# A change to a kernel

A Trainium2 kernel in raw Bass. Each change is traced through the code before it is run; then its result is given, and at the end why.

## The inputs

From the reference program:

~~~python
kernel_name = 'mk_xattn_seq_d4_seqx_r2_28bf42'
~~~

The reference program's inputs, by name, type and shape:

~~~text
x: float32 [4, 1024, 512]
ctx_2048: float32 [4, 64, 1024]
mask_S_fk1: float32 [1024]
mask_S_fk0: float32 [1024]
L0_xattn_wq: float32 [512, 512]
L0_xattn_wk: float32 [1024, 128]
L0_xattn_wv: float32 [1024, 128]
L0_xattn_wo: float32 [512, 512]
L0_xattn_norm_w: float32 [512]
L1_xattn_Wq: float32 [512, 1024]
L1_xattn_Wk: float32 [1024, 1024]
L1_xattn_Wv: float32 [1024, 1024]
L1_xattn_Wo: float32 [1024, 512]
L1_xattn_bo: float32 [512]
L1_xattn_token_indices_A: int32 [2]
L1_xattn_token_indices_B: int32 [2]
L2_xattn_wq: float32 [512, 512]
L2_xattn_wk: float32 [1024, 128]
L2_xattn_wv: float32 [1024, 128]
L2_xattn_wo: float32 [512, 512]
L2_xattn_norm_w: float32 [512]
L3_xattn_Wq: float32 [512, 1024]
L3_xattn_Wk: float32 [1024, 1024]
L3_xattn_Wv: float32 [1024, 1024]
L3_xattn_Wo: float32 [1024, 512]
L3_xattn_bo: float32 [512]
L3_xattn_token_indices_A: int32 [2]
L3_xattn_token_indices_B: int32 [2]
~~~

## The kernel

This version passes the check below. Parts that the changes do not touch are left out, as marked.

~~~python
from contextlib import ExitStack
import numpy as np
import concourse.bass as bass
from concourse import mybir
F32 = mybir.dt.float32
F32R = mybir.dt.float32r
I32 = mybir.dt.int32
ALU = mybir.AluOpType
ACT = mybir.ActivationFunctionType
AX_X = mybir.AxisListType.X
P = 128
BATCH = 4
TOKENS = 1024
D = 512
DC = D // P
KEYS = 64
CTX = 1024
CC = CTX // P
HEADS = 16
KVH = 4
HD_G = D // HEADS
HK = HEADS * KEYS
KC = HK // P
BLK = 512
NBLK = TOKENS // BLK
TT = BLK // P
HALF = 512
HH = HALF // KEYS
STEPS = 8
PAIRS = 2
ITS = PAIRS * BATCH
G_SCALE = float(np.float32(1.0) / np.sqrt(np.float32(HD_G)))
M_SCALE = 0.125
SUPPRESS = 20.0
EPS = 1e-5
AUX = TT * NBLK * KEYS + DC
def bass_cross_attention_stack(nc, xT, ctxT, wkvM, wkvG, wqG, woG, wqM, woM, normw, bo, masks, idx, xs):
    ctx = ExitStack()
    with ctx:
        def sb(name, shape, dt=F32):
            return ctx.enter_context(nc.sbuf_tensor(name, shape, dt))
        def sem(name):
            return ctx.enter_context(nc.semaphore(name))
        sFM = nc.dram_tensor("s_fm", (PAIRS, KC, DC, P, BATCH, P), F32, kind="Internal").ap()
        sFN = nc.dram_tensor("s_fn", (PAIRS, KC, BATCH // 2, 2, P, D), F32, kind="Internal").ap()
        sKG = nc.dram_tensor("s_kg", (PAIRS, P, 2, BATCH, KEYS), F32, kind="Internal").ap()
        sVG = nc.dram_tensor("s_vg", (PAIRS, BATCH, KEYS, P), F32, kind="Internal").ap()
        sAux = nc.dram_tensor("s_aux", (PAIRS, P, AUX), F32, kind="Internal").ap()
# ... lines 49 to 52 left out
        X = [sb(f"x{b}", [P, DC, BLK]) for b in range(NBLK)]
# ... lines 54 to 62 left out
        wqo = sb("wqo", [P, 2, DC, D], F32R)
        wraw = sb("wraw", [P, DC, D])
        ring = sb("ring", [P, 4, BLK])
        spare = sb("spare", [P, BLK])
        aux = sb("aux", [P, AUX])
# ... lines 68 to 80 left out
        def bank(name):
            return ctx.enter_context(nc.psum_tensor(name, [P, 512], F32))
        OB = [bank(f"OB{c}") for c in range(4)]
        TB = bank("TB")
        MX = bank("MX")
        SB = [bank(f"SB{i}") for i in range(2)]
        FB = [OB[2], OB[3], TB, MX]
        names = ("cx_hi cx_lo w_hi w_lo made taken g_hi kv_hi f_hi f_lo folded ev_a ev_d "
                 "ld_w ws_scaled ws_hi ws_lo c_in c_norm "
                 "c_made c_f c_eq c_m1 c_m2 c_m3 c_both c_sel c_scale bias_a bias_b aux_st zero idented ld_vg "
                 "ld_kg ld_x0 ld_x1 ld_aux stored0 stored1 scores copied biased maxed evac shifted "
                 "exped hsummed summed normed trans prodd pt_hi pt_lo mixed ot_hi ot_lo outd xnew xb_hi xb_lo_p xb_lo_d "
                 "qchunk qd q_hi q_lo x_hi x_lo x_sq rmsd sq_added powd invd fold_hi fa_lo fb_lo").split()
        S = {n: sem("s_" + n) for n in names}
        w_in = [sem(f"s_w_in{i}") for i in range(4)]
        f_in = [sem(f"s_f_in{i}") for i in range(4)]
        f_st = [sem(f"s_f_st{i}") for i in range(6)]
        wg_in = [sem(f"s_wg_in{i}") for i in range(4)]
        cx_in = [sem(f"s_cx_in{i}") for i in range(2)]
        g_st = [sem(f"s_g_st{i}") for i in range(PAIRS)]
        ld_ring = [sem(f"s_ld_ring{i}") for i in range(4)]
        block = ctx.enter_context(nc.Block())
        cx = prob[0][:, 0:2, :].rearrange("p a (b n) -> p (a b) n", n=BATCH * KEYS)
        w32 = [prob[1][:, s, :].rearrange("p (c m) -> p c m", c=CC) for s in range(4)]
        wG = X[0][:, :, :].rearrange("p a n -> p (a n)").rearrange("p (s c m) -> p s c m", s=2, c=CC)
        cxhl = xhl[:, :, :, :].rearrange("p s a (b n) -> p s (a b) n", n=BATCH * KEYS)
        flatN = foldN[:, :, :, :].rearrange("p s c n -> p (s c n)")
        whl = [flatN[:, i * 2048:(i + 1) * 2048].rearrange("p (s c m) -> p s c m", s=2, c=CC) for i in range(4)]
        f32 = [X[1][:, i, :] for i in range(4)]
        fhl = [pT[:, i, :, :] for i in range(2)]
        kv = [foldM[:, :, i, 0:BATCH * KEYS] for i in range(2)]
        stK = [xqhl[:, lp, 0, :].rearrange("p (s n) -> p s n", s=2) for lp in range(PAIRS)]
        stV = [pF[:, lp, 0:2 * P].rearrange("p (h n) -> p h n", h=2) for lp in range(PAIRS)]
        kG4 = kG[:, :, :].rearrange("p s (j n) -> p s j n", j=KVH)
        cst = sqsum[:, 0:64]
        idxi = small[:, 56:64].bitcast(I32)
        GROUP = 3
        MASKED = 2 * PAIRS * KC
        AFTER = 3
        EARLY = MASKED - STEPS
        ALL = PAIRS * GROUP + MASKED
        def g_step(lp, i):
            return i if lp == 0 else GROUP + (AFTER + i + 1) + i
        def m_step(n):
            return GROUP + n + min(max(n - AFTER, 0), GROUP)
        lower = prob[0][:, 0:2, :].rearrange("p a (o n) -> p (a o) n", n=BLK)
        upper = prob[0][:, 2:4, :].rearrange("p a (o n) -> p (a o) n", n=BLK)
        STAGES = (ring, lower, upper, X[0], wraw, X[1])
        HOME = ((0, 2, 4, 0, 2, 4, 0, 2) + (3, 1, 2) * 5 + (3,)
                + (4, 3, 4, 3, 4, 3, 5, 3))
        def staged(n):
            return STAGES[HOME[n]]
        def uses(n):
            return HOME[:n].count(HOME[n])
        def stores(home):
            return HOME.count(home)
        def own(n, i, r):
            if n // KC % 2 == 0:
                flat = staged(n)[:, 2 * i:2 * i + 2, :].rearrange("p o (b h k) -> p (o b) h k", b=BATCH, h=2)
                return flat[:, :, r, :], FB[2 * i + r][:, :].rearrange("p (ob k) -> p ob k", k=KEYS)
            return staged(n)[:, 2 * i + r, :], FB[2 * i + r][:, :]
        def t_bank(ph, t):
            return MX if t % 2 else TB
        def kg_part(it, r):
            src = sKG[it // BATCH].rearrange("(j d) s b k -> b d s j k", d=HD_G)[it % BATCH]
            return kG4[32 * r:32 * r + 32, :, :, KEYS * r:KEYS * (r + 1)].bitcast(F32), src
        def fold_part(i, part):
            if i < 8:
                return foldM[:, part, i % 4, (i // 4) * HALF:(i // 4 + 1) * HALF]
            return foldN[:, part, i - 8, :]
        @block.sync
        def _(sp):
            for h in range(2):
                sp.dma_start(cx[:, 4 * h:4 * h + 4], ctxT[:, 4 * h:4 * h + 4]).then_inc(cx_in[h], 16)
                sp.dma_start(wG[:, 0, 4 * h:4 * h + 4], wkvG[0, 0, :, 4 * h:4 * h + 4]).then_inc(wg_in[h], 16)
            for h in range(2):
                sp.dma_start(wG[:, 1, 4 * h:4 * h + 4], wkvG[0, 1, :, 4 * h:4 * h + 4]).then_inc(wg_in[2 + h], 16)
            def w_load(n):
                if n >= 4:
                    sp.wait_ge(S["w_lo"], n - 3)
                sp.dma_start(w32[n % 4], wkvM[n]).then_inc(w_in[n % 4], 16)
            def f_load(n):
                if n >= 4:
                    sp.wait_ge(S["f_lo"], n - 3)
                src = (wqM if n // KC % 2 == 0 else woM)[n // (2 * KC), n % KC]
                sp.dma_start(f32[n % 4], src).then_inc(f_in[n % 4], 16)
            def f_store(n):
                lp, t = n // (2 * KC), n % KC
                for i in range(2):
                    sp.wait_ge(S["ev_a"], 2 * n + i + 1)
                    sp.wait_ge(S["ev_d"], 2 * n + i + 1)
                    if n // KC % 2 == 0:
                        dst = sFM[lp, t, 2 * i:2 * i + 2].rearrange("o p b n -> p o (b n)")
                    else:
                        dst = sFN[lp, t, i].rearrange("r p d -> p r d")
                    sp.dma_start(dst, staged(n)[:, 2 * i:2 * i + 2, :]).then_inc(f_st[HOME[n]], 16)
            def g_store(lp, i):
                sp.wait_ge(S["taken"], g_step(lp, i) + 1)
                if i == 0:
                    sp.dma_start(sKG[lp].rearrange("p s b k -> p s (b k)"), stK[lp].bitcast(F32)).then_inc(g_st[lp], 16)
                else:
                    sp.dma_start(sVG[lp, 2 * (i - 1):2 * i].rearrange("b k n -> (b k) n"),
                                 stV[lp][:, i - 1]).then_inc(g_st[lp], 16)
            def kg_load(it):
                for r in range(4):
                    sp.dma_start(*kg_part(it, r)).then_inc(S["ld_kg"], 16)
            def vg_load(it):
                for a in range(2):
                    sp.dma_start(vG[64 * a:64 * a + 64, :], sVG[it // BATCH, it % BATCH]).then_inc(S["ld_vg"], 16)
            for n in range(4):
                w_load(n)
                if n < 2:
                    f_load(n)
            sp.dma_start(cst[:, 16:24], normw).then_inc(S["c_in"], 16)
            sp.dma_start(idxi[:, 0:4], idx[0].partition_broadcast(P)).then_inc(S["c_in"], 16)
            sp.dma_start(idxi[:, 4:8], idx[1].partition_broadcast(P)).then_inc(S["c_in"], 16)
            sp.dma_start(cst[:, 0:16], masks).then_inc(S["c_in"], 16)
            sp.dma_start(cst[:, 24:32], bo).then_inc(S["c_in"], 16)
            for n in range(4, MASKED + 9):
                if n < MASKED:
                    w_load(n)
                if n == 5:
                    for i in range(GROUP):
                        g_store(0, i)
                    for i in range(2):
                        for h in range(2):
                            sp.dma_start(wG[:, i, 4 * h:4 * h + 4], wkvG[1, i, :, 4 * h:4 * h + 4]).then_inc(wg_in[2 * i + h], 16)
                    f_load(2)
                    f_load(3)
                if 0 <= n - 12 < GROUP:
                    g_store(1, n - 12)
                if n >= 9:
                    f_store(n - 9)
                if n - 9 == MASKED - 3:
                    sp.wait_ge(f_st[4], 32 * stores(4))
                    sp.wait_ge(S["ws_lo"], DC)
                    sp.dma_start(wraw[:, :, :], woG[0]).then_inc(S["ld_w"], 16)
                    sp.wait_ge(g_st[0], 3 * 16)
                    vg_load(0)
                if 4 <= n - 3 < MASKED:
                    f_load(n - 3)
                if n == 16:
                    sp.wait_ge(f_st[4], 32 * 2)
                    sp.dma_start(wraw[:, :, :], wqG[0]).then_inc(S["ld_w"], 16)
                if n == 20:
                    sp.wait_ge(f_st[0], 32 * stores(0))
                if 20 <= n < 20 + DC:
                    sp.dma_start(ring[:, n - 20, :], xT[0, 0, :, n - 20, :]).then_inc(ld_ring[n - 20], 16)
                if n == MASKED:
                    for c in range(DC):
                        sp.wait_ge(S["x_lo"], c + 1)
                        sp.wait_ge(S["x_sq"], c + 1)
                        sp.dma_start(ring[:, c, :], xT[0, 1, :, c, :]).then_inc(ld_ring[c], 16)
            sp.wait_ge(f_st[3], 32 * stores(3))
            sp.dma_start(X[0][:, :, :], xT[0, 0]).then_inc(S["ld_x0"], 16)
            def body(it, lp, first, last):
                b = it - BATCH * lp
                nxt = (it + 1) // BATCH
                def x_of(blk):
                    return xs[it, blk] if lp else xT[it, blk]
                def ring_load(slot, src, *waits):
                    for name, count in waits:
                        sp.wait_ge(S[name], count)
                    sp.dma_start(ring[:, slot, :], src).then_inc(ld_ring[slot], 16)
                def half(hf, c):
                    return sFM[lp, 4 * hf:4 * hf + 4, c, :, b, :].rearrange("t p n -> p t n")
                def half_load(hf, c, *waits):
                    for name, count in waits:
                        sp.wait_ge(S[name], count)
                    sp.dma_start(ring[:, c, :].rearrange("p (t n) -> p t n", t=4), half(hf, c)).then_inc(ld_ring[c], 16)
                if not first:
                    sp.wait_ge(S["scores"], 32 * it - 16)
                    kg_load(it)
                    for c in range(DC):
                        ring_load(c, x_of(0)[:, c, :], ("fb_lo", 12 * it + c - 3))
                    vg_load(it)
                    sp.wait_ge(S["ws_lo"], 8 * it + 4)
                    sp.dma_start(wraw[:, :, :], woG[lp]).then_inc(S["ld_w"], 16)
                    for c in range(DC):
                        half_load(0, c, ("x_lo", 8 * it + c + 1), ("x_sq", 8 * it + c + 1))
# ... lines 261 to 272 left out
                if first:
                    sp.wait_ge(f_st[5], 32 * stores(5))
                else:
                    sp.wait_ge(S["stored1"], 16 * it)
# ... lines 277 to 282 left out
                if not last:
                    sp.wait_ge(S["ws_lo"], 8 * it + 8)
                    sp.dma_start(wraw[:, :, :], wqG[nxt]).then_inc(S["ld_w"], 16)
                for t in range(KC):
                    sp.wait_ge(S["fb_lo"], 12 * it + t + 1)
                    for r in range(2):
                        sp.dma_start(ring[64 * r:64 * r + 64, t % 4, :],
                                     sFN[lp, t, b // 2, r, 64 * (b % 2):64 * (b % 2) + 64, :]).then_inc(ld_ring[t % 4], 16)
            for it in range(ITS):
                body(it, it // BATCH, it == 0, it == ITS - 1)
# ... lines 293 to 295 left out
        def _(pe):
            def three(out, a_hi, a_lo, b_hi, b_lo, start, stop):
                pe.matmul(out, a_hi, b_hi, start=start, stop=False)
                pe.matmul(out, a_hi, b_lo, start=False, stop=False)
                return pe.matmul(out, a_lo, b_hi, start=False, stop=stop)
            pe.wait_ge(cx_in[0], 16)
            def g_made(lp, i):
                step = g_step(lp, i)
                if step >= 2:
                    pe.wait_ge(S["taken"], step - 1)
                for c in range(CC):
                    if i < 2 and c % 4 == 0:
# ... lines 308 to 316 left out
                last.then_inc(S["made"], 1)
            def m_made(n):
                step = m_step(n)
                pe.wait_ge(S["taken"], step - 1)
                if n == 0:
                    pe.wait_ge(S["cx_lo"], 2)
                if n == EARLY:
                    pe.wait_ge(S["q_lo"], 4)
                pe.wait_ge(S["w_lo"], n + 1)
                for c in range(CC):
                    last = three(OB[step % 2][:, 0:BATCH * KEYS], whl[n % 4][:, 0, c, :], whl[n % 4][:, 1, c, :],
                                 cxhl[:, 0, c, :], cxhl[:, 1, c, :], c == 0, c == CC - 1)
                last.then_inc(S["made"], 1)
            def folding(n):
                pe.wait_ge(S["taken"], m_step(n) + 1)
                pe.wait_ge(S["f_lo"], n + 1)
                w, x = fhl[n % 2], kv[n % 2]
                parts = ((0, 0), (0, 1), (1, 0))
                for i in range(2):
                    if n > 0:
                        pe.wait_ge(S["ev_a"], 2 * n + i - 1)
                        pe.wait_ge(S["ev_d"], 2 * n + i - 1)
                    for a in range(2 if n // KC % 2 == 0 else 1):
                        for m, (p, q) in enumerate(parts):
                            for r in range(2):
                                rows = slice(64 * r, 64 * r + 64)
                                if n // KC % 2 == 0:
                                    cut = slice((2 * i + a) * P, (2 * i + a + 1) * P)
                                    last = pe.matmul(FB[2 * i + r][:, 256 * a:256 * a + 256], w[rows, p, cut], x[rows, q, :],
                                                     start=(m == 0), stop=(m == 2))
                                else:
                                    last = pe.matmul(FB[2 * i + r][:, :], x[rows, p, i * P:(i + 1) * P], w[rows, q, :],
                                                     start=(m == 0), stop=(m == 2))
                    last.then_inc(S["folded"], 1)
            for i in range(GROUP):
                g_made(0, i)
            for n in range(EARLY):
                m_made(n)
                if n > 0:
                    folding(n - 1)
                if 0 <= n - AFTER < GROUP:
                    g_made(1, n - AFTER)
            folding(EARLY - 1)
            pe.wait_ge(S["idented"], 4)
            def q_bound(it, ph, first):
                k = 4 * it + ph
                a = 2 * it + ph
                for c in range(DC):
                    if ph == 1 and c in (1, 2):
                        transposes(it, 1, 2 * c - 2, first)
                        transposes(it, 1, 2 * c - 1, first)
                    elif ph == 1 and c == DC - 1:
                        mixing(it, 1, 0)
                    elif c == DC - 1 and not first:
                        transposes(it, 0, 0, first)
                        transposes(it, 0, 1, first)
                    if ph == 0:
                        pe.wait_ge(S["ws_lo"], 8 * it + c + 1)
                    pe.wait_ge(S["x_lo"], 4 * a + c + 1)
                    for j in range(4):
                        if c == 0 and first:
                            if j == 0:
                                pe.wait_ge(S["taken"], ALL if ph else ALL - STEPS)
                            elif j == 2:
                                pe.wait_ge(S["ev_a"], (2 * MASKED if ph else 2 * EARLY) - 1)
                            elif j == 3:
                                pe.wait_ge(S["ev_d"], (2 * MASKED if ph else 2 * EARLY) - 1)
                        elif c == 0:
                            pe.wait_ge(S["xnew"], 4 * (k - 2) + j + 1)
                        last = three(OB[j][:, :], wqo[:, 0, c, j * P:(j + 1) * P], wqo[:, 1, c, j * P:(j + 1) * P],
                                     xqhl[:, 0, c % 2, :], xqhl[:, 1, c % 2, :], c == 0, c == DC - 1)
                        if c == DC - 1:
                            last.then_inc(S["qd"], 1)
                    if c < DC - 1:
                        last.then_inc(S["qchunk"], 1)
                pe.wait_ge(S["sq_added"], 3 * a + 3)
                if ph == 1:
                    pe.wait_ge(S["copied"], 16 * it + 8)
                elif not first:
                    pe.wait_ge(S["biased"], 16 * it)
                for tt in range(TT):
                    last = pe.matmul(SB[1][:, tt:tt + 1], sqsum[:, tt * P:(tt + 1) * P], ones, start=True, stop=True)
                last.then_inc(S["qchunk"], 1)
            def transposes(it, ph, t, first, tail=False):
                k = 4 * it + ph
                pr = prob[(ph - 1) % 2]
                pe.wait_ge(S["normed"], 8 * (k - 1) + 4 * (t // 4) + 4)
                if first and ph == 1 and t < 2:
                    pe.wait_ge(S["ev_d" if t else "ev_a"], 2 * MASKED)
                elif ph == 0:
                    pe.wait_ge(S["pt_lo"], 16 * it - 8 + max(t - 1, 0))
# ... lines 408 to 421 left out
            def open_out(it, ph, c, tail=False):
                k = 4 * it + ph
                if ph < 2 and not tail:
                    pe.wait_ge(S["q_lo"], 4 * (2 * it + ph) + c + 1)
                else:
                    pe.wait_ge(S["xnew"], 4 * (k - 2) + c + 1)
# ... lines 428 to 440 left out
            def mixing(it, ph, m):
                k = 4 * it + ph
                pe.wait_ge(S["pt_hi"], 8 * (k - 1) + 4 * m + 4)
                if m == 0:
                    pe.wait_ge(S["ld_vg"], 32 * (it + 1))
                for i in range(4):
                    for a in range(2):
                        rows = slice(64 * a, 64 * a + 64)
                        g = 2 * m + a
                        last = pe.matmul(t_bank(ph, a)[32 * i:32 * i + 32, :], vG[rows, g * HD_G:(g + 1) * HD_G], pF[rows, i, :],
                                         start=True, stop=True)
                last.then_inc(S["mixed"], 1)
            def out_part(it, ph, j, part):
                a = 2 * it + ph - 1
                pe.wait_ge(S["ot_lo"], 4 * a + j + 1)
                if ph == 1 and part == 0:
                    pe.wait_ge(S["ws_lo"], 8 * it + 4 + j + 1)
                for c in (2 * part, 2 * part + 1):
                    if j == 0:
                        open_out(it, ph, c)
                    last = three(OB[c][:, :], wqo[:, 0, j, c * P:(c + 1) * P], wqo[:, 1, j, c * P:(c + 1) * P],
                                 oT[:, 0, j % 2, :], oT[:, 1, j % 2, :], j == 0, j == 3)
                    if j == 3:
                        last.then_inc(S["outd"], 1)
            def scores(it, ph, u, first):
                k = 4 * it + ph
                hf, tt = u // 4, u % 4
                if u >= 2 and ph < 2:
                    pe.wait_ge(S["copied"], 16 * it + 8 * ph + u - 1)
                elif u >= 2:
                    pe.wait_ge(S["biased"], 16 * it + 8 * (ph - 2) + u - 1)
                elif u == 1 and ph < 2:
                    pe.wait_ge(S["rmsd"], 2 * it + ph + 1)
                elif ph == 0 and not first:
                    pe.wait_ge(S["biased"], 16 * it - 1)
                elif ph in (1, 2):
                    pe.wait_ge(S["copied"], 16 * it + 8 * ph - 1 + u)
                elif ph == 3:
                    pe.wait_ge(S["biased"], 16 * it + 7 + u)
                out = SB[u % 2]
                tok = slice(tt * P, (tt + 1) * P)
                if ph < 2:
                    a = 2 * it + ph
                    if u == 0:
                        pe.wait_ge(S["ld_kg"], 64 * (it + 1))
                    for i in range(2):
                        j = 2 * hf + i
                        if tt == 0:
                            pe.wait_ge(S["q_lo"], 4 * a + j + 1)
                        last = three(out[:, i * 256:(i + 1) * 256], qT[:, 0, j, tok], qT[:, 1, j, tok],
                                     kG[:, 0, j * 256:(j + 1) * 256], kG[:, 1, j * 256:(j + 1) * 256], True, True)
                else:
                    e = 2 * it + ph - 2
                    for c in range(DC):
                        if u == 0:
                            if c == 2:
                                pe.wait_ge(S["xb_lo_d"], e + 1)
                            else:
                                pe.wait_ge(S["xb_lo_p"], 3 * e + min(c, 2) + 1)
                            pe.wait_ge(S["fa_lo"], 4 * it + c + 1)
                        if u == 4:
                            pe.wait_ge(S["fb_lo"], 12 * it + c + 1)
                        last = three(out[:, :], xhl[:, 0, c, tok], xhl[:, 1, c, tok],
                                     foldM[:, 0, c, hf * HALF:(hf + 1) * HALF], foldM[:, 1, c, hf * HALF:(hf + 1) * HALF],
                                     c == 0, c == DC - 1)
                last.then_inc(S["scores"], 1)
            def grouped_first(it):
                for u in range(STEPS):
                    scores(it, 0, u, True)
                    m_made(EARLY + u)
                    if u > 0:
                        folding(EARLY + u - 1)
                folding(MASKED - 1)
            def grouped_masked(it, tail=False):
                for u in range(STEPS):
                    if u % 2 == 0 and u > 0:
                        transposes(it, 0, u, False, tail)
                        transposes(it, 0, u + 1, False, tail)
                    if u > 0:
                        product(it, 0, u - 1, False, tail)
                    if not tail:
                        scores(it, 0, u, False)
                product(it, 0, KC - 1, False, tail)
            def grouped_grouped(it, first):
                scores(it, 1, 0, first)
                transposes(it, 1, 4, first)
                transposes(it, 1, 5, first)
                scores(it, 1, 1, first)
                out_part(it, 1, 0, 0)
                scores(it, 1, 2, first)
                transposes(it, 1, 6, first)
                transposes(it, 1, 7, first)
                out_part(it, 1, 0, 1)
                scores(it, 1, 3, first)
                out_part(it, 1, 1, 0)
                scores(it, 1, 4, first)
                out_part(it, 1, 1, 1)
                mixing(it, 1, 1)
# ... lines 539 to 585 left out
            def body(it, first):
                q_bound(it, 0, first)
                if first:
                    grouped_first(it)
                else:
                    grouped_masked(it)
                q_bound(it, 1, first)
                grouped_grouped(it, first)
                masked_grouped(it, first)
                masked_masked(it, first)
# ... lines 596 to 600 left out
        def _(act):
            def w_hi(n):
                act.wait_ge(w_in[n % 4], 16 * (n // 4 + 1))
                if n >= 4:
                    act.wait_ge(S["made"], m_step(n - 4) + 1)
                act.activation(whl[n % 4][:, 0], w32[n % 4], ACT.Copy).then_inc(S["w_hi"], 1)
            def f_hi(n):
                act.wait_ge(f_in[n % 4], 16 * (n // 4 + 1))
                if n >= 2:
                    act.wait_ge(S["folded"], 2 * (n - 1))
                act.activation(fhl[n % 2][:, 0, :], f32[n % 4], ACT.Copy).then_inc(S["f_hi"], 1)
            def kv_hi(n):
                act.wait_ge(S["made"], m_step(n) + 1)
                if n >= 2:
                    act.wait_ge(S["folded"], 2 * (n - 1))
                act.activation(kv[n % 2][:, 0, :], OB[m_step(n) % 2][:, 0:BATCH * KEYS], ACT.Copy).then_inc(S["kv_hi"], 1)
            def taken_out(n):
                for i in range(2):
                    act.wait_ge(S["folded"], 2 * n + i + 1)
                    if uses(n) and i == 0:
                        act.wait_ge(f_st[HOME[n]], 32 * uses(n))
                    if n == EARLY and i == 0:
                        act.wait_ge(S["ws_lo"], DC)
                    if HOME[n] == 5 and i == 0:
                        act.wait_ge(S["f_lo"], MASKED)
                    to, out = own(n, i, 0)
                    act.activation(to, out, ACT.Copy).then_inc(S["ev_a"], 1)
            def x_hi(it, ph, c, first):
                a = 2 * it + ph
                act.wait_ge(ld_ring[c], 16 * (8 * it + (ph + 1 if first else 2 * ph + 1)))
                if not (first and ph == 0 and c < 2):
                    act.wait_ge(S["qchunk"], 4 * a + c - 1)
                act.activation(xqhl[:, 0, c % 2, :], ring[:, c, :], ACT.Copy).then_inc(S["x_hi"], 1)
                if c >= 2:
                    act.wait_ge(S["sq_added"], 3 * a + 1)
                elif not (first and ph == 0):
                    act.wait_ge(S["sq_added"], 3 * a - 1 + c)
                act.activation(xsq[:, c % 2, :], ring[:, c, :], ACT.Square).then_inc(S["x_sq"], 1)
            def ws_hi(it, i):
                c = i % DC
                if i < DC:
                    act.wait_ge(S["ws_scaled"], 4 * it + c + 1)
                else:
                    if c == 0:
                        act.wait_ge(S["ld_w"], 32 * (it + 1))
                    if c < DC - 1:
                        act.wait_ge(S["qchunk"], 4 * (2 * it + 1) + c + 1)
                act.activation(wqo[:, 0, c, :], wraw[:, c, :], ACT.Copy).then_inc(S["ws_hi"], 1)
            def g_hi(lp):
                step = g_step(lp, 0)
                act.wait_ge(S["made"], step + 1)
                act.activation(stK[lp][:, 0], OB[step % 2][:, 0:BATCH * KEYS], ACT.Copy).then_inc(S["g_hi"], 1)
            for h in range(2):
                act.wait_ge(cx_in[h], 16)
                act.activation(cxhl[:, 0, 4 * h:4 * h + 4, :], cx[:, 4 * h:4 * h + 4, :], ACT.Copy).then_inc(S["cx_hi"], 1)
            for n in range(2):
                w_hi(n)
            g_hi(0)
            for n in range(2, 4):
                w_hi(n)
            f_hi(0)
            for n in range(EARLY):
                kv_hi(n)
                if n == AFTER:
                    g_hi(1)
                w_hi(n + 4)
                if n > 0:
                    taken_out(n - 1)
                f_hi(n + 1)
                if 17 <= n < 17 + DC:
                    ws_hi(0, n - 17)
                if 12 <= n < 16:
                    if n == 12:
                        act.wait_ge(S["zero"], 1)
                        act.wait_ge(g_st[0], 3 * 16)
                    act.dma_start(*kg_part(0, n - 12)).then_inc(S["ld_kg"], 16)
                if n == 20:
                    for i in range(PAIRS):
                        act.wait_ge(g_st[i], 3 * 16)
                    act.wait_ge(S["bias_b"], PAIRS)
                    x_hi(0, 0, 0, True)
                    x_hi(0, 0, 1, True)
            taken_out(EARLY - 1)
            def exp(it, ph, u):
                if ph < 2:
                    act.wait_ge(S["evac"], 8 * (2 * it + ph) + u + 1)
                else:
                    act.wait_ge(S["shifted"], 8 * (2 * it + ph - 2) + u + 1)
                own = prob[ph % 2][:, u % 4, (u // 4) * HALF:(u // 4 + 1) * HALF]
                if ph < 2:
                    if u == 0:
                        act.wait_ge(S["invd"], 2 * it + ph + 1)
                    act.activation(own, own, ACT.Exp, scale=inv[ph][:, u % 4:u % 4 + 1]).then_inc(S["exped"], 1)
                else:
                    act.activation(own, own, ACT.Exp).then_inc(S["exped"], 1)
            def q_hi(a):
                for j in range(4):
                    act.wait_ge(S["qd"], 4 * a + j + 1)
                    act.activation(qT[:, 0, j, :], OB[j][:, :], ACT.Copy).then_inc(S["q_hi"], 1)
            def copied(it, ph, u):
                act.wait_ge(S["scores"], 8 * (4 * it + ph) + u + 1)
                own = prob[ph][:, u % 4, (u // 4) * HALF:(u // 4 + 1) * HALF]
                act.activation(own.rearrange("p (i a k) -> p a i k", a=2, k=KEYS),
                               SB[u % 2][:, :].rearrange("p (a i k) -> p a i k", a=2, k=KEYS), ACT.Copy).then_inc(S["copied"], 1)
            def pt_hi(it, ph, t):
                act.wait_ge(S["trans"], 8 * (4 * it + ph - 1) + t + 1)
                if ph in (0, 3) and t in (3, 5, 7):
                    act.wait_ge(S["prodd"], 3 * (2 * it - (ph == 0)) + t // 2)
                to = pT[:, t % 2, 0, :] if ph in (0, 3) else pF[:, t % 4, :]
                act.activation(to, t_bank(ph, t)[:, :], ACT.Copy).then_inc(S["pt_hi"], 1)
            def ot_hi(a, j):
                act.wait_ge(S["mixed"], 2 * a + j // 2 + 1)
                act.activation(oT[:, 0, j % 2, :], t_bank(1, j)[:, :], ACT.Copy).then_inc(S["ot_hi"], 1)
            def part_hi(it, i, first):
                if i < 4:
                    act.wait_ge(ld_ring[i % 4], 16 * (8 * it + (3 if first else 2)))
                else:
                    act.wait_ge(ld_ring[i % 4], 16 * (8 * it + 2 * (1 + i // 4)))
                act.activation(fold_part(i, 0), ring[:, i % 4, :], ACT.Copy).then_inc(S["fold_hi"], 1)
            def xb_hi(it, ph, chunks=range(DC)):
                k = 4 * it + ph
                for c in chunks:
                    act.wait_ge(S["xnew"], 4 * (k - 1) + c + 1)
                    act.activation(xhl[:, 0, c, :], X[ph - 1][:, c, :], ACT.Copy).then_inc(S["xb_hi"], 1)
            def store(it, blk):
                act.wait_ge(S["xnew"], 16 * it + 4 * (3 + blk))
                act.dma_start(xs[it + BATCH, blk], X[blk][:, :, :]).then_inc(S[f"stored{blk}"], 16)
            def body(it, first, last):
                if not first:
                    x_hi(it, 0, 0, first)
                    x_hi(it, 0, 1, first)
                    exp(it - 1, 3, STEPS - 2)
                x_hi(it, 0, 2, first)
                if not first:
                    exp(it - 1, 3, STEPS - 1)
                x_hi(it, 0, 3, first)
                if not first:
                    pt_hi(it, 0, 0)
                    pt_hi(it, 0, 1)
                q_hi(2 * it)
                for u in range(STEPS):
                    if not first and u >= 2:
                        pt_hi(it, 0, u)
                    if not first and u == 1:
                        store(it - 1, 0)
                    if u == 6:
                        x_hi(it, 1, 0, first)
                        x_hi(it, 1, 1, first)
                    if first and u == 0:
                        act.wait_ge(f_st[1], 32 * stores(1))
                        act.wait_ge(f_st[2], 32 * stores(2))
                    copied(it, 0, u)
                    if u > 0:
                        exp(it, 0, u - 1)
                    if not first and u < 4:
                        part_hi(it, u, first)
                    if first:
                        kv_hi(EARLY + u)
                        if EARLY + u + 4 < MASKED:
                            w_hi(EARLY + u + 4)
                        if u > 0:
                            taken_out(EARLY + u - 1)
                        if EARLY + u + 1 < MASKED:
                            f_hi(EARLY + u + 1)
                exp(it, 0, STEPS - 1)
                if first:
                    taken_out(MASKED - 1)
                x_hi(it, 1, 2, first)
                pt_hi(it, 1, 0)
                pt_hi(it, 1, 1)
                ws_hi(it, DC)
                x_hi(it, 1, 3, first)
                pt_hi(it, 1, 2)
                pt_hi(it, 1, 3)
                ws_hi(it, DC + 1)
                ws_hi(it, DC + 2)
                if not first:
                    store(it - 1, 1)
                ot_hi(2 * it, 0)
                ot_hi(2 * it, 1)
                q_hi(2 * it + 1)
                copied(it, 1, 0)
                pt_hi(it, 1, 4)
                pt_hi(it, 1, 5)
                copied(it, 1, 1)
                ws_hi(it, DC + 3)
                exp(it, 1, 0)
                for u in range(2, STEPS):
                    if u == 5:
                        ot_hi(2 * it, 2)
# ... lines 791 to 833 left out
                for s in range(1, STEPS):
# ... lines 835 to 838 left out
                    if 2 <= s < 2 + DC and not last:
                        ws_hi(it + 1, s - 2)
                    if s >= 2:
                        exp(it, 3, s - 2)
# ... lines 843 to 855 left out
        def _(dve):
            def lo_part(out, psum, hi):
                return dve.tensor_tensor(out, psum, hi.bitcast(F32), ALU.subtract)
            dve.memset(gscale, G_SCALE).then_inc(S["idented"], 1)
            dve.memset(ones, 1.0).then_inc(S["idented"], 1)
            dve.memset(small[:, 12:16], -0.5).then_inc(S["idented"], 1)
            dve.memset(kG[:, :, :].bitcast(F32), 0.0).then_inc(S["zero"], 1)
            def w_lo(n):
                dve.wait_ge(S["w_hi"], n + 1)
                lo_part(whl[n % 4][:, 1], w32[n % 4], whl[n % 4][:, 0]).then_inc(S["w_lo"], 1)
            def f_lo(n):
                dve.wait_ge(S["f_hi"], n + 1)
                lo_part(fhl[n % 2][:, 1, :], f32[n % 4], fhl[n % 2][:, 0, :]).then_inc(S["f_lo"], 1)
            def g_out(lp, i):
                bank = OB[g_step(lp, i) % 2]
                if i == 0:
                    dve.wait_ge(S["g_hi"], lp + 1)
                    lo_part(stK[lp][:, 1], bank[:, 0:BATCH * KEYS], stK[lp][:, 0]).then_inc(S["taken"], 1)
                else:
                    dve.wait_ge(S["made"], g_step(lp, i) + 1)
                    dve.tensor_copy(stV[lp][:, i - 1], bank[:, 0:P]).then_inc(S["taken"], 1)
            def kv_lo(n):
                dve.wait_ge(S["kv_hi"], n + 1)
                lo_part(kv[n % 2][:, 1, :], OB[m_step(n) % 2][:, 0:BATCH * KEYS], kv[n % 2][:, 0, :]).then_inc(S["taken"], 1)
            def taken_out(n):
                for i in range(2):
                    dve.wait_ge(S["folded"], 2 * n + i + 1)
                    if uses(n) and i == 0:
                        dve.wait_ge(f_st[HOME[n]], 32 * uses(n))
                    if n == EARLY and i == 0:
                        dve.wait_ge(S["ws_lo"], DC)
                    to, out = own(n, i, 1)
                    dve.tensor_copy(to, out).then_inc(S["ev_d"], 1)
# ... lines 889 to 892 left out
            for n in range(2):
                w_lo(n)
            for i in range(GROUP):
                g_out(0, i)
            for n in range(2, 4):
                w_lo(n)
            f_lo(0)
            for n in range(EARLY):
                kv_lo(n)
                if 0 <= n - AFTER < GROUP:
                    g_out(1, n - AFTER)
                w_lo(n + 4)
                if n > 0:
                    taken_out(n - 1)
                f_lo(n + 1)
            taken_out(EARLY - 1)
            def pt_lo(it, ph, t):
                dve.wait_ge(S["pt_hi"], 8 * (4 * it + ph - 1) + t + 1)
                lo_part(pT[:, t % 2, 1, :], t_bank(ph, t)[:, :], pT[:, t % 2, 0, :]).then_inc(S["pt_lo"], 1)
            def ot_lo(a, j):
                dve.wait_ge(S["ot_hi"], 4 * a + j + 1)
                lo_part(oT[:, 1, j % 2, :], t_bank(1, j)[:, :], oT[:, 0, j % 2, :]).then_inc(S["ot_lo"], 1)
            def part_lo(it, i):
                dve.wait_ge(S["fold_hi"], 16 * it + i + 1)
                lo_part(fold_part(i, 1), ring[:, i % 4, :], fold_part(i, 0)).then_inc(S["fa_lo"], 1)
            def q_lo(it, ph):
                a = 2 * it + ph
                for j in range(4):
                    if j == 3:
                        dve.wait_ge(S["qchunk"], 4 * a + 4)
                        dve.tensor_scalar(inv[ph], SB[1][:, 0:TT], 1.0 / D, EPS, ALU.mult, ALU.add
                                          ).then_inc(S["rmsd"], 1)
                    dve.wait_ge(S["q_hi"], 4 * a + j + 1)
                    lo_part(qT[:, 1, j, :], OB[j][:, :], qT[:, 0, j, :]).then_inc(S["q_lo"], 1)
            def evac(it, ph, u, first):
# ... lines 928 to 930 left out
                if ph < 2:
# ... lines 932 to 936 left out
                    dve.reduce_max(hmax[u % 2], own, AX_X).then_inc(S["maxed"], 1)
                    return
                dve.wait_ge(S["scores"], 8 * k + u + 1)
                if ph == 2 and u == 0:
# ... lines 941 to 953 left out
            def sums(it, ph, u, first):
                k = 4 * it + ph
                dve.wait_ge(S["exped"], 8 * k + u + 1)
                own = prob[ph % 2][:, u % 4, (u // 4) * HALF:(u // 4 + 1) * HALF].rearrange("p (h k) -> p h k", k=KEYS)
                if not (first and ph == 0 and u < 2):
                    dve.wait_ge(S["summed"], 8 * k + u - 1)
                dve.reduce_sum(hsum[u % 2], own, AX_X).then_inc(S["hsummed"], 1)
                dve.wait_ge(S["hsummed"], 8 * k + u + 1)
                if not (first and ph == 0 and u < 2):
                    dve.wait_ge(S["normed"], 8 * k + u - 1)
                dve.reciprocal(rsum[u % 2], hsum[u % 2]).then_inc(S["summed"], 1)
            def xnew(it, ph, chunks=range(DC)):
                k = 4 * it + ph
                blk = (ph - 1) % 2
                for c in chunks:
                    dve.wait_ge(S["outd"], 4 * (k - 1) + c + 1)
                    if ph in (1, 2):
                        if c == 0:
                            dve.wait_ge(S[f"ld_x{blk}"], 16 * (it + 1))
                        dve.tensor_tensor(X[blk][:, c, :], OB[c][:, :], X[blk][:, c, :], ALU.add).then_inc(S["xnew"], 1)
                    else:
                        dve.scalar_tensor_tensor(out=X[blk][:, c, :], in0=OB[c][:, :], scalar=bout[:, c:c + 1],
                                                 in1=X[blk][:, c, :], op0=ALU.add, op1=ALU.add).then_inc(S["xnew"], 1)
            def xb_lo(it, ph):
                dve.wait_ge(S["xb_hi"], 4 * (2 * it + ph - 1) + 3)
                lo_part(xhl[:, 1, 2, :], X[ph - 1][:, 2, :], xhl[:, 0, 2, :]).then_inc(S["xb_lo_d"], 1)
            def body(it, first):
                if not first:
                    pt_lo(it, 0, 0)
                    pt_lo(it, 0, 1)
                q_lo(it, 0)
                for u in range(STEPS):
                    if not first and u >= 2:
                        pt_lo(it, 0, u)
                    if not first and u == STEPS - 1:
                        xnew(it, 0)
                    evac(it, 0, u, first)
                    if u > 0:
                        sums(it, 0, u - 1, first)
                    if not first and u < 4:
                        part_lo(it, u)
                    if first:
                        kv_lo(EARLY + u)
                        if EARLY + u + 4 < MASKED:
                            w_lo(EARLY + u + 4)
                        if u > 0:
                            taken_out(EARLY + u - 1)
                        if EARLY + u + 1 < MASKED:
                            f_lo(EARLY + u + 1)
                if first:
                    taken_out(MASKED - 1)
                sums(it, 0, STEPS - 1, first)
                ot_lo(2 * it, 0)
                ot_lo(2 * it, 1)
                q_lo(it, 1)
                evac(it, 1, 0, first)
                for u in range(1, STEPS):
                    if u == 5:
                        ot_lo(2 * it, 2)
                    evac(it, 1, u, first)
                    if u == 5:
                        ot_lo(2 * it, 3)
                    sums(it, 1, u - 1, first)
                    if first and 3 <= u < 3 + DC:
                        part_lo(it, u - 3)
                xnew(it, 1, (0, 1))
                sums(it, 1, STEPS - 1, first)
                xnew(it, 1, (2, 3))
                xb_lo(it, 1)
                ot_lo(2 * it + 1, 0)
                ot_lo(2 * it + 1, 1)
                evac(it, 2, 0, first)
                for s in range(2, STEPS):
                    if s == 5:
                        ot_lo(2 * it + 1, 2)
# ... lines 1029 to 1057 left out
        def _(pool):
# ... lines 1059 to 1065 left out
            def ws_scale(it, c, lp):
                if c == 0:
                    pool.wait_ge(S["ld_w"], 32 * it + 16)
                pool.tensor_tensor(wraw[:, c, :], wraw[:, c, :],
                                   norms[:, 4 * lp + c:4 * lp + c + 1].broadcast_to([P, D]), ALU.mult
                                   ).then_inc(S["ws_scaled"], 1)
            def ws_lo(it, i):
                c = i % DC
                pool.wait_ge(S["ws_hi"], 8 * it + i + 1)
                pool.tensor_tensor(wqo[:, 1, c, :], wraw[:, c, :], wqo[:, 0, c, :].bitcast(F32), ALU.subtract
                                   ).then_inc(S["ws_lo"], 1)
            keys = xsq[:, 0, 0:2 * KEYS].rearrange("p (w k) -> p w k", w=2)
# ... lines 1078 to 1136 left out
            def less_max(it, ph, u):
                own = prob[ph % 2][:, u % 4, (u // 4) * HALF:(u // 4 + 1) * HALF].rearrange("p (h k) -> p h k", k=KEYS)
                pool.wait_ge(S["maxed"], 8 * (4 * it + ph) + u + 1)
                pool.tensor_tensor(own, own, hmax[u % 2].unsqueeze(2).broadcast_to([P, HH, KEYS]), ALU.subtract
                                   ).then_inc(S["evac"], 1)
            def norm(it, ph, u):
                own = prob[ph % 2][:, u % 4, (u // 4) * HALF:(u // 4 + 1) * HALF].rearrange("p (h k) -> p h k", k=KEYS)
                pool.wait_ge(S["summed"], 8 * (4 * it + ph) + u + 1)
                pool.tensor_tensor(own, own, rsum[u % 2].unsqueeze(2).broadcast_to([P, HH, KEYS]), ALU.mult
                                   ).then_inc(S["normed"], 1)
            def x_lo(it, ph, c, first):
                a = 2 * it + ph
                pool.wait_ge(S["x_hi"], 4 * a + c + 1)
                if not (first and ph == 0 and c < 2):
                    pool.wait_ge(S["qchunk"], 4 * a + c - 1)
                pool.tensor_tensor(xqhl[:, 1, c % 2, :], ring[:, c, :], xqhl[:, 0, c % 2, :].bitcast(F32),
                                   ALU.subtract).then_inc(S["x_lo"], 1)
                if c == 0:
                    return
                pool.wait_ge(S["x_sq"], 4 * a + c + 1)
                if c == 1:
# ... lines 1158 to 1163 left out
            def part_lo(it, i):
                pool.wait_ge(S["fold_hi"], 16 * it + i + 1)
                pool.tensor_tensor(fold_part(i, 1), ring[:, i % 4, :], fold_part(i, 0).bitcast(F32), ALU.subtract
                                   ).then_inc(S["fb_lo"], 1)
            def xb_lo(it, ph):
                for c in (0, 1, 3):
                    pool.wait_ge(S["xb_hi"], 4 * (2 * it + ph - 1) + c + 1)
                    pool.tensor_tensor(xhl[:, 1, c, :], X[ph - 1][:, c, :], xhl[:, 0, c, :].bitcast(F32),
                                       ALU.subtract).then_inc(S["xb_lo_p"], 1)
            def inverse(it, ph):
                a = 2 * it + ph
                pool.wait_ge(S["rmsd"], a + 1)
                pool.tensor_tensor(inv[ph], inv[ph], mhalf, ALU.pow).then_inc(S["powd"], 1)
                pool.wait_ge(S["powd"], a + 2)
                pool.tensor_tensor(inv[ph], inv[ph], gscale, ALU.mult).then_inc(S["invd"], 1)
# ... lines 1179 to 1234 left out
def _chunked(w):
    return w.reshape(-1, P, w.shape[1]).transpose(1, 0, 2)
def kernel(**inputs):
    import numpy as _np
# ... lines 1239 to 1244 left out
    data = {
        "xT": h["x"].reshape(BATCH, NBLK, BLK, DC, P).transpose(0, 1, 4, 3, 2),
        "ctxT": h["ctx_2048"].reshape(BATCH * KEYS, CC, P).transpose(2, 1, 0),
        "wkvM": _np.concatenate([col_blocks(h[m + w]) for m in masked for w in ("Wk", "Wv")]),
        "wkvG": _np.stack([_np.stack([_chunked(h[g + w]) for w in ("wk", "wv")]) for g in grouped]),
        "wqG": _np.stack([_chunked(h[g + "wq"]) for g in grouped]),
        "woG": _np.stack([_chunked(h[g + "wo"]) for g in grouped]),
        "wqM": _np.stack([h[m + "Wq"].T.reshape(KC, P, D) for m in masked]),
# ... lines 1253 to 1260 left out
    for name, a in data.items():
        a = _np.ascontiguousarray(a)
        arrays[f"in_{name}_dram"] = a
        args.append(nc.dram_tensor(f"in_{name}_dram", a.shape, _mybir.dt.from_np(a.dtype), kind="ExternalInput").ap())
    shape = (ITS + BATCH, NBLK, P, DC, BLK)
    args.append(nc.dram_tensor("out_0_dram", shape, _mybir.dt.float32, kind="ExternalOutput").ap())
    bass_cross_attention_stack(nc, *args)
    r = _run(nc, [arrays], core_ids=[0])
    xs = r.results[0]["out_0_dram"]
    return _np.ascontiguousarray(xs[ITS:].transpose(0, 1, 4, 3, 2)).reshape(BATCH, TOKENS, D)
~~~

## The check

Each version is built for the chip and then run in the instruction-level simulator with its race detector on. The run must end, and the outputs must be finite and agree with the reference within bounds. A version can fail by a data race, a semaphore race, a deadlock, NaN or inf, wrong values, a read of memory that it has not written, or a refusal by the build. The simulator fills memory that was never written with NaN and refuses most reads of bytes that still belong to an earlier tile.

## Change 1, to the kernel above

~~~diff
--- before.py
+++ after.py
@@ -117,8 +117,11 @@
         GROUP = 3
         MASKED = 2 * PAIRS * KC
         AFTER = 3
-        EARLY = MASKED - STEPS
+        EARLY = MASKED - STEPS - 4
         ALL = PAIRS * GROUP + MASKED
+        def late(u):
+            first = EARLY + u + min(u, 4)
+            return range(first, first + (2 if u < 4 else 1))
         def g_step(lp, i):
             return i if lp == 0 else GROUP + (AFTER + i + 1) + i
         def m_step(n):
@@ -126,8 +129,7 @@
         lower = prob[0][:, 0:2, :].rearrange("p a (o n) -> p (a o) n", n=BLK)
         upper = prob[0][:, 2:4, :].rearrange("p a (o n) -> p (a o) n", n=BLK)
         STAGES = (ring, lower, upper, X[0], wraw, X[1])
-        HOME = ((0, 2, 4, 0, 2, 4, 0, 2) + (3, 1, 2) * 5 + (3,)
-                + (4, 3, 4, 3, 4, 3, 5, 3))
+        HOME = (0, 2, 4, 0, 2, 0) + (3, 1, 2) * 4 + (3, 1) + (4, 3) * 5 + (5, 3)
         def staged(n):
             return STAGES[HOME[n]]
         def uses(n):
@@ -219,13 +221,13 @@
                     vg_load(0)
                 if 4 <= n - 3 < MASKED:
                     f_load(n - 3)
+                if n == 13:
+                    sp.wait_ge(f_st[4], 32)
+                    sp.dma_start(wraw[:, :, :], wqG[0]).then_inc(S["ld_w"], 16)
                 if n == 16:
-                    sp.wait_ge(f_st[4], 32 * 2)
-                    sp.dma_start(wraw[:, :, :], wqG[0]).then_inc(S["ld_w"], 16)
-                if n == 20:
                     sp.wait_ge(f_st[0], 32 * stores(0))
-                if 20 <= n < 20 + DC:
-                    sp.dma_start(ring[:, n - 20, :], xT[0, 0, :, n - 20, :]).then_inc(ld_ring[n - 20], 16)
+                if 16 <= n < 16 + DC:
+                    sp.dma_start(ring[:, n - 16, :], xT[0, 0, :, n - 16, :]).then_inc(ld_ring[n - 16], 16)
                 if n == MASKED:
                     for c in range(DC):
                         sp.wait_ge(S["x_lo"], c + 1)
@@ -376,7 +378,7 @@
                     for j in range(4):
                         if c == 0 and first:
                             if j == 0:
-                                pe.wait_ge(S["taken"], ALL if ph else ALL - STEPS)
+                                pe.wait_ge(S["taken"], ALL if ph else ALL - MASKED + EARLY)
                             elif j == 2:
                                 pe.wait_ge(S["ev_a"], (2 * MASKED if ph else 2 * EARLY) - 1)
                             elif j == 3:
@@ -507,9 +509,10 @@
             def grouped_first(it):
                 for u in range(STEPS):
                     scores(it, 0, u, True)
-                    m_made(EARLY + u)
-                    if u > 0:
-                        folding(EARLY + u - 1)
+                    for n in late(u):
+                        m_made(n)
+                        if n > EARLY:
+                            folding(n - 1)
                 folding(MASKED - 1)
             def grouped_masked(it, tail=False):
                 for u in range(STEPS):
@@ -667,14 +670,14 @@
                 if n > 0:
                     taken_out(n - 1)
                 f_hi(n + 1)
-                if 17 <= n < 17 + DC:
-                    ws_hi(0, n - 17)
+                if 14 <= n < 14 + DC:
+                    ws_hi(0, n - 14)
                 if 12 <= n < 16:
                     if n == 12:
                         act.wait_ge(S["zero"], 1)
                         act.wait_ge(g_st[0], 3 * 16)
                     act.dma_start(*kg_part(0, n - 12)).then_inc(S["ld_kg"], 16)
-                if n == 20:
+                if n == 17:
                     for i in range(PAIRS):
                         act.wait_ge(g_st[i], 3 * 16)
                     act.wait_ge(S["bias_b"], PAIRS)
@@ -754,14 +757,14 @@
                         exp(it, 0, u - 1)
                     if not first and u < 4:
                         part_hi(it, u, first)
-                    if first:
-                        kv_hi(EARLY + u)
-                        if EARLY + u + 4 < MASKED:
-                            w_hi(EARLY + u + 4)
-                        if u > 0:
-                            taken_out(EARLY + u - 1)
-                        if EARLY + u + 1 < MASKED:
-                            f_hi(EARLY + u + 1)
+                    for n in late(u) if first else ():
+                        kv_hi(n)
+                        if n + 4 < MASKED:
+                            w_hi(n + 4)
+                        if n > EARLY:
+                            taken_out(n - 1)
+                        if n + 1 < MASKED:
+                            f_hi(n + 1)
                 exp(it, 0, STEPS - 1)
                 if first:
                     taken_out(MASKED - 1)
@@ -992,14 +995,14 @@
                         sums(it, 0, u - 1, first)
                     if not first and u < 4:
                         part_lo(it, u)
-                    if first:
-                        kv_lo(EARLY + u)
-                        if EARLY + u + 4 < MASKED:
-                            w_lo(EARLY + u + 4)
-                        if u > 0:
-                            taken_out(EARLY + u - 1)
-                        if EARLY + u + 1 < MASKED:
-                            f_lo(EARLY + u + 1)
+                    for n in late(u) if first else ():
+                        kv_lo(n)
+                        if n + 4 < MASKED:
+                            w_lo(n + 4)
+                        if n > EARLY:
+                            taken_out(n - 1)
+                        if n + 1 < MASKED:
+                            f_lo(n + 1)
                 if first:
                     taken_out(MASKED - 1)
                 sums(it, 0, STEPS - 1, first)
~~~

### Trace

1. Hunks, in order.
   - Constants: EARLY goes from 24 to 20. New `late(u)` gives ranges of n. ALL is unchanged (6 + 32 = 38).
   - HOME: new staging order over ring, lower, upper, X[0], wraw, X[1]; it moves `uses`, `stores` and f_st waits.
   - sync: wqG[0] load into wraw at n == 13 after f_st[4] >= 32; ring loads of xT[0,0] at n = 16..19.
   - PE `q_bound`: taken threshold becomes ALL - MASKED + EARLY.
   - PE `grouped_first`: m_made and folding over `late(u)`.
   - ACT early loop: ws_hi at n = 14..17, x_hi at n == 17.
   - ACT body: late work over `late(u)`.
   - DVE body: the same for kv_lo, w_lo, taken_out, f_lo.

2. Does `late` cover 20..31 once each? u=0: first = 20, giving 20, 21. u=1: 22, 23. u=2: 24, 25. u=3: 26, 27. u=4: 28, then 29, 30, 31 for u=5, 6, 7. Every n appears once and ascending, so the three engines agree.

3. HOME written out: 0:0, 1:2, 2:4, 3:0, 4:2, 5:0, then 6..17 = (3,1,2) four times, 18:3, 19:1, 20:4, 21:3, 22:4, ... 28:4, 29:3, 30:5, 31:3. Length 6+12+2+10+2 = 32. Stores: home 0 three (0, 3, 5), home 1 five (7, 10, 13, 16, 19), home 2 six (last 17), home 3 eleven, home 4 six, home 5 one.

4. X[0] is now staged first at n=6 rather than 8, while wG aliases X[0]. Is wG still being read? PE issues g_made(1,2) at n=5 and folding(6) at n=7. `act.wait_ge(S["folded"], 2 * n + i + 1)` needs 13 for n=6, and the Trainium skill's TensorE page has matmuls start and complete in program order. Lines of g_made are partly left out, but its matmuls stand before that increment. No overlap there.

5. Ring: n=5 has uses = 2, so the wait is f_st[0] >= 64, covering stores 0 and 3. Store 3 is issued at sync n=12 behind w_load(12), which needs w_lo >= 9; DVE supplies that at n=4, before its taken_out(5) at n=6. The ring reload at sync n=16 waits 32 * 3 = 96, and store 5 is issued at n=14. Closed by `sp.wait_ge(f_st[0], 32 * stores(0))`.

6. wraw: before n=13 only store 2 (sync n=11) uses home 4, so 32 is the full count. taken_out(20) is the next writer, and 20 == EARLY brings `wait_ge(S["ws_lo"], DC)` on both ACT and DVE. The later woG[0] load waits 32 * 6 after store 28. The wraw handovers hold.

7. `q_bound` first: 38 - 32 + 20 = 26, which equals six group steps plus m = 0..19. OB[2] and OB[3] wait ev_a and ev_d >= 39, the i=0 evacuation of n=19. The thresholds match the new EARLY. m_made(20) still waits q_lo >= 4 before OB is reused.

8. prob[0] holds homes 1 and 2, and `copied(0, u)` writes prob[0]. The guard is printed in the ACT body:
   `if first and u == 0:` then `act.wait_ge(f_st[1], 32 * stores(1))` and the same for f_st[2].
   It stands ahead of copied(0, 0), and so ahead of all of `late(0)` on ACT. With five home-1 stores the first threshold is 160, which includes store 19. Can store 19 be issued before ACT gets past this line?

9. Sync calls `f_store(n - 9)` at loop n, so store 19 is at n = 28. That iteration starts with `if n < MASKED: w_load(n)`. For 28 this is `sp.wait_ge(S["w_lo"], n - 3)`, that is w_lo >= 25, so w_lo(0) to w_lo(24) must have run. The wait is ahead of the store on the same queue.

10. Who supplies the 25th? DVE runs w_lo(0..3) before its early loop, then `w_lo(n + 4)` for n in range(EARLY), last at n=19: w_lo(23). That totals 24. w_lo(24) is in the DVE body at u=0, n=20, and begins `dve.wait_ge(S["w_hi"], n + 1)`, i.e. w_hi >= 25.

11. ACT likewise: w_hi(0..3) first, then `w_hi(n + 4)` up to w_hi(23), making 24. w_hi(24) comes from `late(0)` at n=20, printed after the f_st[1] wait and after copied(0, 0). The cycle is: ACT waits for f_st[1] = 160; that needs store 19 on sync; sync stands at w_load(28) for w_lo = 25; DVE needs w_hi = 25; ACT issues that only after its f_st[1] wait.

12. Could anything else raise these counts? f_st is incremented only in `f_store`, and w_lo only in `w_lo`, whose calls are printed. The DVE lines left out before its loop (889 to 892) stand before `w_lo(0)`; even so, each printed call is fixed to its n, and ACT's w_hi calls are all in printed code up to this point. Stores 7, 10, 13 and 16 give only 128, so the wait at 160 cannot be met without store 19.

13. Do the constants of the passing version disagree with this reading? There the last home 1 was n=21 and home 2 n=22. Store 22 was at sync n=31, where w_load(31) needs w_lo >= 28; DVE's early loop with EARLY = 24 reaches w_lo(27), exactly 28. So the margin there was exact, and moving EARLY to 20, with `w_load(n)` ahead of `f_store(n - 9)` on sync, needs the last prob[0] home to be no later than 18. HOME[19] = 1 misses by one.

14. Does the stall come before some other fault? Until this point sync reaches loop 27: w_load(27) needs 24, available; f_load(24) needs f_lo >= 21, and f_lo(20) is done at DVE n=19. Store 18 goes out at n=27. PE can finish q_bound(0,0), and scores(0, 0), m_made(20), m_made(21), then waits in folding(20) for taken >= 27, which needs kv_hi(20) on ACT. It stops as well.

15. Remaining: home 5 at n=30 keeps its `f_lo` >= MASKED wait, and f_lo(31) comes at n=30, before taken_out(30). Pool's order around bias_b is left out and not judged.

16. Weighing: steps 4 to 7 leave no fault in the new aliases. The cycle of steps 8 to 11 depends on no timing; it holds on every schedule and is met in the first pass, before any output is written. The forecast is that the run stops with ACT, sync, DVE and PE all waiting.

Verdict before the run: it deadlocks (chance of passing: 3 in 100).

### Result

The version deadlocked.

~~~text
DeadlockException: Deadlock detected!
simulate(): machine quiescent with 23 timeline(s) still parked — deadlock:
  core 0 I-11509: parked on SemWait { wait: SyncWait { sync_type: semaphore, id: 185, ant_name: Some("s_f_st1"), wait_mode: sem_ge_imm, wait_value: Some(160), wait_reg: None }, receive_overhead_ns: 4 }
  core 0 I-14379: parked on SemWait { wait: SyncWait { sync_type: semaphore, id: 141, ant_name: Some("s_copied"), wait_mode: sem_ge_imm, wait_value: Some(1), wait_reg: None }, receive_overhead_ns: 7 }
  core 0 I-18338: parked on SemWait { wait: SyncWait { sync_type: semaphore, id: 143, ant_name: Some("s_maxed"), wait_mode: sem_ge_imm, wait_value: Some(1), wait_reg: None }, receive_overhead_ns: 35 }
[cut]
~~~

## Trying a fix

Steps 8 to 13 found this fault: the wait on `s_f_st1` for 160 is `32 * stores(1)` and needs store 19, held behind `w_load(28)`. The change's `(3, 1)` in `HOME` set it off. `s_copied` and `s_maxed` at 1 are downstream; the message is cut. The last home 1 must be 18.

~~~diff
--- before.py
+++ after.py
@@ -130,5 +130,5 @@
         upper = prob[0][:, 2:4, :].rearrange("p a (o n) -> p (a o) n", n=BLK)
         STAGES = (ring, lower, upper, X[0], wraw, X[1])
-        HOME = (0, 2, 4, 0, 2, 0) + (3, 1, 2) * 4 + (3, 1) + (4, 3) * 5 + (5, 3)
+        HOME = (0, 2, 4, 0, 2, 0) + (3, 1, 2) * 4 + (1, 3) + (4, 3) * 5 + (5, 3)
         def staged(n):
             return STAGES[HOME[n]]
~~~

Store 18 now completes the 160. It goes out at sync n=27, where `w_load(27)` needs `w_lo` at 24, which the early loop reaches. Store counts stay the same. Reusing home 1 after 16 needs store 16, at n=25, whose `w_load` needs 22, available before `taken_out(18)`. Home 3 moves to 19, and 21 waits for a store that needs 25, supplied at n=20. The left-out Pool order remains the main risk, though a small one. Chance of passing: 87 in 100.

The patched version passed the check.

The pass confirms that ending home 1 at 18 removes the stall, and no fault showed in the simulator from Pool's unprinted order; the patched version was not run on a chip. The patch cures the fault and keeps `EARLY` and `late`. It gives up slack: home 1 is reused from 16 to 18 and home 3 from 19 to 21, two tiles apart where it was three. "The last home 1 must be 18" is too strict: no later than 18 is enough.

## Why change 1 failed

The rule comes from the code: waits on one queue run in program order, so a store that the next phase waits for must not stand behind a load that needs work which comes only after that wait. Before the change the last prob[0] store, n = 22, stood behind `w_load(31)`, whose 28 `w_lo(27)` just met. The Trainium skill's page on hangs lists unsatisfiable semaphore waits as a cause, so a chip would hang too (not run).

The trace in hindsight. The forecast was right, and steps 8 to 11 decided it. Step 6 is loose in calling `taken_out(20)` the next writer of `wraw`: Pool's `ws_scale` writes it in place first, and the `ws_lo` >= `DC` wait covers that too. Step 13 gave the limit that the patched version keeps. DVE likely parked ahead of step 10's `w_hi` wait, at `s_copied` 1 in a left-out part of `evac`; the cycle is unaffected, since `copied(0, 0)` also follows ACT's wait. Step 4 rests partly on left-out `g_made` lines, and step 12 assumes that no left-out call raises the counts. The result bears out step 12's reading; the patched version's pass is consistent with steps 4 to 7, for the simulator.

To carry over. When a phase boundary or a staging order moves, check that no store which the next phase waits for is queued behind a load whose own wait needs work that comes only after the phase's wait: here the count 24 against `w_load(28)`'s 25.
